# State-space token rows fused with text, linear attention, ternary-weight feed-forward

A Trainium2 kernel in raw Bass, and a series of changes to it. Each change is traced through the code, then its result is given.

The kernel builds 256 token rows per batch from a discretised diagonal state-space model, places 77 text rows after them in a DRAM buffer, and runs decayed linear attention and a quantised feed-forward block over 21 tiles of 16 positions for 8 batches. Five hand-written engine queues share one software pipeline: at step `s` the feed-forward of tile `s`, the attention of tile `s + 1`, the first norm of tile `s + 2` and row generation of tile `s + 4` are in flight. Two set-up steps, two loops and three static steps cover the tiles. The large `arena` buffer holds raw weights and preparation data first and feed-forward data later, and eight PSUM banks are reused. In the steps, semaphores whose thresholds count tiles order the reuse of SBUF and PSUM bytes and the reads of the DRAM rows.

## The inputs

The reference program's inputs, by name, type and shape:

~~~text
x: float32 [8, 256, 64, 2]
txt: float32 [8, 77, 512]
L0_tok_log_dt: float32 [256]
L0_tok_B_ri: float32 [256, 64, 2]
L0_tok_inv_A_real: float32 [256, 64]
L0_tok_A_imag: float32 [256, 64]
L0_attn_w_qkv: float32 [512, 1536]
L0_attn_w_out: float32 [512, 512]
L0_attn_decay_param: float32 [16]
L0_ffn_w1: float32 [2048, 512]
L0_ffn_b1: float32 [2048]
L0_ffn_gamma: float32 [2048]
L0_ffn_beta: float32 [2048]
L0_ffn_w2: float32 [512, 2048]
L0_ffn_b2: float32 [512]
~~~

## The kernel

This version passes the check below.

~~~python
import concourse.bass as bass
from concourse import mybir
from contextlib import ExitStack
P = 128
BATCH = 8
N_ROWS = 256
N_STATE = 64
TXT = 77
D = 512
SEQ = N_ROWS + TXT
HEADS = 16
FF = 2048
STEP_T = P // BATCH
TILES = -(-SEQ // STEP_T)
SEQ_PAD = TILES * STEP_T
ROW_TILES = N_ROWS // STEP_T
LAST_T = SEQ - (TILES - 1) * STEP_T
PAIRS = N_ROWS // 2
TP = STEP_T // 2
LO = 64
HI = D // LO
DC = D // P
FC = FF // P
FG = FF // 512
LN_EPS = 1e-5
QUANT_EPS = 1e-5
DEN_EPS = 1e-6
ROUND = 12582912.0
def early_fusion_kernel(nc, x, txt, log_dt, B_ri, inv_A_real, A_imag, w_qkv, w_out, decay_param,
                        w1, b1, gamma, beta, w2, b2, out):
    f32 = mybir.dt.float32
    bf16 = mybir.dt.bfloat16
    ALU = mybir.AluOpType
    ACT = mybir.ActivationFunctionType
    AX = mybir.AxisListType
    MULT, ADD, SUB, MAX, MIN = ALU.mult, ALU.add, ALU.subtract, ALU.max, ALU.min
    tokens = nc.dram_tensor("token_rows", (BATCH, SEQ_PAD, D), f32, kind="Internal").ap()
    ctx = ExitStack()
    with ctx:
        def sb(name, shape, dt=f32):
            return ctx.enter_context(nc.sbuf_tensor(name, shape, dt))
        def sem(name):
            return ctx.enter_context(nc.semaphore(name))
        wqkv_sb = sb("wqkv_sb", [P, DC, 3 * D])
        wout_sb = sb("wout_sb", [P, DC, D])
        w1T = sb("w1T", [P, DC, FF], bf16)
        w2T = sb("w2T", [P, FC, D], bf16)
        ident = sb("ident", [P, P])
        head_ones = sb("head_ones", [P, P])
        decay_pattern = sb("decay_pattern", [P, D])
        small = sb("small", [P, 96])
        tab = sb("tab", [P, 2, 3, PAIRS, 8])
        coef = sb("coef", [P, 2, PAIRS, BATCH])
        low = sb("low", [P, 2, TP, LO])
        high = sb("high", [P, 2, TP, P])
        kprod = sb("kprod", [P, 2, TP * LO])
        kst = sb("kst", [P, TP * LO])
        h_sb = sb("h_sb", [P, 2, D])
        xn = sb("xn", [P, D])
        xT = sb("xT", [P, DC, P])
        attn_work = sb("attn_work", [P, 4 * 2 * D])
        eqk = attn_work[:, 0:2 * D].rearrange("p (a n) -> p a n", a=2)
        rqk = attn_work[:, 2 * D:4 * D].rearrange("p (a n) -> p a n", a=2)
        kx = attn_work[:, 4 * D:6 * D].rearrange("p (a n) -> p a n", a=2)
        scan = attn_work[:, 6 * D:8 * D].rearrange("p (a n) -> p a n", a=2)
        squares = attn_work[:, 0:2 * 9 * P].rearrange("p (r l n) -> p r l n", r=2, l=9)
        outT = sb("outT", [P, D])
        ones = outT[:, 0:P]
        arena = sb("arena", [P, 2, FC * D])
        w1_raw = arena[:, 0, :]
        w2_raw = arena[:, 1, :]
        g = arena[:, 0, 0:FF]
        y = arena[:, 0, FF:2 * FF]
        z3 = arena[:, 0, 2 * FF:3 * FF]
        yqT = arena[:, 0, 3 * FF:3 * FF + FF // 2].bitcast(bf16).rearrange("p (f n) -> p f n", f=FC)
        b1_bc = arena[:, 1, 0:FF]
        gamma_bc = arena[:, 1, FF:2 * FF]
        beta_bc = arena[:, 1, 2 * FF:3 * FF]
        LATE = 3 * FF
        b2_bc = arena[:, 0, 3 * FF + FF // 2:3 * FF + FF // 2 + D]
        h1 = arena[:, 1, LATE:LATE + 2 * D].rearrange("p (a n) -> p a n", a=2)
        xc = arena[:, 1, LATE + 2 * D:LATE + 3 * D]
        out_sb = arena[:, 1, LATE + 3 * D:LATE + 4 * D]
        xqT = arena[:, 0, 3 * FF + FF // 2 + D:3 * FF + FF // 2 + D + D // 2].bitcast(bf16).rearrange(
            "p (f n) -> p f n", f=DC)
        x_raw = arena[:, 1, 0:2048].rearrange("p (c n) -> p c n", c=BATCH)
        prep = arena[:, 1, 2048:2048 + 3072].rearrange("p (a n) -> p a n", a=2)
        ct = arena[:, 1, 5120:5120 + 2048].rearrange("p (r c n) -> p r c n", r=2, c=BATCH)
        par = high[:, :, :, :].rearrange("p a b c -> p (a b) c")
        p_ia, p_im, p_zp, p_zi, p_1m, p_1p, p_den, p_u, p_v, p_ar, p_ai, p_gr, p_gi = (
            par[:, i, :] for i in range(13))
        b_raw = par[:, 14:16, :].rearrange("p a n -> p (a n)")
        def col(i, n=1):
            return small[:, i:i + n]
        round_up, round_down, neg_half = col(0), col(1), col(2)
        mean1, rstd1, ve1 = col(4, 2), col(6), col(7)
        mean2, rstd2, ve2 = col(8, 2), col(10), col(11)
        mean3, rstd3, ve3 = col(12, 2), col(14), col(15)
        am2, ra2, sc2, am3, ra3, sc3, inv3 = (col(16 + i) for i in range(7))
        r1 = col(23)
        amx2, amx3 = col(24), col(25)
        w_abs, w_mean, w_scale = col(26, 2), col(28, 2), col(30, 2)
        hdt, ldt, ddt = col(32, 2), col(34, 2), col(36, 2)
        dec = col(40, DC)
        dec_e = col(44, DC)
        stats1 = col(48, 6)
        stats2 = col(54, 6)
        stats3 = col(60, 24)
        carry = sb("carry", [P, 2, DC, BATCH])
        banks = [ctx.enter_context(nc.psum_tensor(f"bank{i}", [P, 512], f32)) for i in range(8)]
        ps_t, ps_q, ps_k, ps_v, ps_f0, ps_f1, ps_o, ps_s = banks
        ps_f = [ps_f0, ps_f1]
        par_in = sem("par_in"); x_in = sem("x_in"); wqkv_in = sem("wqkv_in"); wout_in = sem("wout_in")
        w1_in = sem("w1_in"); w2_in = sem("w2_in"); bc_in = sem("bc_in"); txt_in = sem("txt_in")
        dec_in = sem("dec_in"); zero_in = sem("zero_in"); b2_in = sem("b2_in")
        const_done = sem("const_done"); bias_done = sem("bias_done"); dA_out = sem("dA_out"); gp_const = sem("gp_const")
        par_exp = sem("par_exp"); dec_exp = sem("dec_exp")
        ct_ready = sem("ct_ready"); planes_T = sem("planes_T"); planes_out = sem("planes_out")
        tables_ready = sem("tables_ready"); dve_chain = sem("dve_chain"); dec_ready = sem("dec_ready")
        high_clear = sem("high_clear")
        w_abs_done = sem("w_abs_done"); w_sum_done = sem("w_sum_done"); w_ternary = sem("w_ternary")
        wT_done = sem("wT_done"); wT_out = sem("wT_out"); scan_clear = sem("scan_clear")
        low_prod = sem("low_prod"); k_operands = sem("k_operands"); k_mm = sem("k_mm")
        kst_ready = sem("kst_ready"); k_stored = sem("k_stored")
        h_in = sem("h_in"); st1 = sem("st1"); mv1 = sem("mv1"); ve1_ready = sem("ve1_ready")
        rstd1_ready = sem("rstd1_ready")
        xn_ready = sem("xn_ready"); xn_T = sem("xn_T"); xT_ready = sem("xT_ready")
        qkv_done = sem("qkv_done"); exps_ready = sem("exps_ready"); phi_ready = sem("phi_ready")
        kv_ready = sem("kv_ready"); carry_ready = sem("carry_ready"); carried = sem("carried")
        scanned = sem("scanned"); qs_ready = sem("qs_ready"); num_ready = sem("num_ready")
        den_done = sem("den_done"); den_clipped = sem("den_clipped"); dinv_ready = sem("dinv_ready")
        outT_ready = sem("outT_ready"); wout_done = sem("wout_done"); h1_ready = sem("h1_ready")
        st2 = sem("st2"); mv2 = sem("mv2"); ve2_ready = sem("ve2_ready"); rstd2_ready = sem("rstd2_ready")
        xc_ready = sem("xc_ready"); amx2_ready = sem("amx2_ready"); am2_ready = sem("am2_ready")
        ra2_ready = sem("ra2_ready"); sc2_ready = sem("sc2_ready"); z1_ready = sem("z1_ready")
        z1_T = sem("z1_T"); xqT_ready = sem("xqT_ready"); h1b_ready = sem("h1b_ready")
        ff1_done = sem("ff1_done"); gpre_ready = sem("gpre_ready"); gelu_ready = sem("gelu_ready")
        st3 = sem("st3"); mv3 = sem("mv3"); ve3_ready = sem("ve3_ready"); rstd3_ready = sem("rstd3_ready")
        yg_ready = sem("yg_ready"); y_ready = sem("y_ready"); amx3_ready = sem("amx3_ready")
        am3_ready = sem("am3_ready"); ra3_ready = sem("ra3_ready"); sc3_ready = sem("sc3_ready")
        z3_ready = sem("z3_ready"); z3_T = sem("z3_T"); yqT_ready = sem("yqT_ready")
        ff2_done = sem("ff2_done"); out_ready = sem("out_ready"); out_stored = sem("out_stored")
        r1_ready = sem("r1_ready")
        N_KDMA = 16
        K_LEAD = 4
        block = ctx.enter_context(nc.Block())
        def wait_apart(eng, semaphore, value):
            if not is_static(value):
                eng.to_reg(value)
            eng.wait_ge(const_done, 1)
            eng.wait_ge(semaphore, value)
        def all_steps(eng, step):
            with eng.Fori(0, 6) as i:
                step(i * 2, 0, True)
                step(i * 2 + 1, 1, True)
            with eng.Fori(6, 9) as i:
                step(i * 2, 0, False)
                step(i * 2 + 1, 1, False)
            for s in (18, 19, 20):
                step(s, s % 2, False)
        def is_static(v):
            return isinstance(v, int)
        def has(s, ahead):
            return not is_static(s) or 0 <= s + ahead < TILES
        @block.sync
        def _(sp):
            sp.dma_start(ldt, log_dt.rearrange("(q r) -> q r", r=2)).then_inc(par_in, 16)
            sp.dma_start(p_ia, inv_A_real.rearrange("(q r) n -> q (r n)", r=2)).then_inc(par_in, 16)
            sp.dma_start(p_im, A_imag.rearrange("(q r) n -> q (r n)", r=2)).then_inc(par_in, 16)
            sp.dma_start(b_raw, B_ri.rearrange("(q r) n z -> q (r n z)", r=2)).then_inc(par_in, 16)
            sp.dma_start(x_raw, x.rearrange("c (q r) n z -> q c (r n z)", r=2)).then_inc(x_in, 16)
            dp = decay_param.rearrange("(k j) -> j k", j=4)
            with nc.allow_non_contiguous_dma(reason="64 words"):
                for j in range(4):
                    sp.dma_start(dec_e[32 * j:32 * j + 32, :],
                                 dp[j:j + 1, :].to_broadcast([32, DC])).then_inc(dec_in, 16)
            sp.dma_start(wqkv_sb[:, :, :], w_qkv.rearrange("(k p) n -> p k n", p=P)).then_inc(wqkv_in, 16)
            sp.dma_start(w1_raw.rearrange("p (f d) -> p f d", d=D),
                         w1.rearrange("(f p) d -> p f d", p=P)).then_inc(w1_in, 16)
            sp.dma_start(wout_sb[:, :, :], w_out.rearrange("(k p) n -> p k n", p=P)).then_inc(wout_in, 16)
            sp.dma_start(tokens[:, N_ROWS:SEQ, :], txt).then_inc(txt_in, 16)
            sp.wait_ge(gp_const, 1)
            for c in range(BATCH):
                sp.dma_start(tokens[c, SEQ:SEQ_PAD, :], kst[0:SEQ_PAD - SEQ, :]).then_inc(zero_in, 16)
            sp.wait_ge(tables_ready, 1)
            sp.wait_ge(planes_out, 4)
            sp.dma_start(w2_raw.rearrange("p (d f) -> p d f", d=DC),
                         w2.rearrange("(d p) f -> p d f", p=P)).then_inc(w2_in, 16)
            def load_h(t, half):
                sp.dma_start(h_sb[:, half, :],
                             tokens[:, bass.ds(t * STEP_T, STEP_T), :].rearrange("c t f -> c t f")
                             ).then_inc(h_in, 16)
            def store_rows(t):
                sp.wait_ge(kst_ready, t + 1)
                for r in range(2):
                    for c in range(BATCH):
                        src = kst[r * 64 + c * HI:r * 64 + (c + 1) * HI, :].rearrange("a (q b) -> a q b", b=LO)
                        dst = tokens[c, bass.ds(t * STEP_T + r, TP, step=2), :] if is_static(t) else \
                            tokens[c, bass.ds(t * STEP_T, STEP_T), :].rearrange("(q r) l -> r q l", r=2)[r]
                        if is_static(t):
                            dst = tokens[c, t * STEP_T:(t + 1) * STEP_T, :].rearrange(
                                "(q r) l -> r q l", r=2)[r]
                        sp.dma_start(dst.rearrange("q (a b) -> a q b", b=LO), src).then_inc(k_stored, 16)
            def step(s, half, rows):
                if not is_static(s):
                    stored = sp.snap((s + 3) * (16 * N_KDMA))
                    summed = sp.snap(s + 1)
                    sp.wait_ge(const_done, 1)
                if has(s, 2):
                    if not is_static(s) or s >= 0:
                        sp.wait_ge(h1_ready, s + 1 if is_static(s) else summed)
                    if rows:
                        sp.wait_ge(k_stored, stored if not is_static(s) else (s + 3) * (16 * N_KDMA))
                    else:
                        sp.wait_ge(k_stored, ROW_TILES * 16 * N_KDMA)
                    load_h(s + 2, half)
                if rows:
                    store_rows(s + K_LEAD)
                if not is_static(s) or s >= 0:
                    sp.wait_ge(out_ready, s + 1)
                    if not is_static(s) or s < TILES - 1:
                        sp.dma_start(out[:, bass.ds(s * STEP_T, STEP_T), :], out_sb).then_inc(out_stored, 16)
                    else:
                        for c in range(BATCH):
                            sp.dma_start(out[c, (TILES - 1) * STEP_T:SEQ, :],
                                         out_sb[c * STEP_T:c * STEP_T + LAST_T, :]).then_inc(out_stored, 16)
            store_rows(0)
            store_rows(1)
            step(-2, 0, True)
            step(-1, 1, True)
            sp.wait_ge(wT_out, FC)
            sp.dma_start(b2_bc, b2.rearrange("(a n) -> a n", a=1).to_broadcast([P, D])).then_inc(b2_in, 16)
            sp.wait_ge(wT_out, 2 * FC)
            for dst, src in ((b1_bc, b1), (gamma_bc, gamma), (beta_bc, beta)):
                sp.dma_start(dst, src.rearrange("(a n) -> a n", a=1).to_broadcast([P, FF])).then_inc(bc_in, 16)
            sp.wait_ge(txt_in, 16)
            sp.wait_ge(zero_in, 16 * BATCH)
            all_steps(sp, step)
            sp.wait_ge(out_stored, 16 * (TILES - 1 + BATCH))
        @block.gpsimd
        def _(pool):
            nc.gpsimd.memset(kst[:, :], 0.0).then_inc(gp_const, 1)
            nc.gpsimd.memset(ident[:, :], 0.0).then_inc(gp_const, 1)
            nc.gpsimd.memset(neg_half, -0.5).then_inc(gp_const, 1)
            pool.wait_ge(gp_const, 3)
            nc.gpsimd.affine_select(out=ident[:, :], in_=ident[:, :], compare_op=ALU.not_equal, fill=1.0,
                                    base=0, pattern=[[-1, P]], channel_multiplier=1).then_inc(const_done, 1)
            def powers(t):
                q0 = t * TP
                if is_static(t):
                    q = slice(q0, q0 + TP)
                else:
                    q = bass.ds(q0, TP)
                def lo(r):
                    return tab[:, r, 0, q, :].unsqueeze(2).to_broadcast([P, TP, 8, 8])
                def mid(r):
                    return tab[:, r, 1, q, :].unsqueeze(3).to_broadcast([P, TP, 8, 8])
                def co(r):
                    return coef[:, r, q, :].unsqueeze(3).to_broadcast([P, TP, 8, 8])
                def top(r):
                    return tab[:, r, 2, q, :].unsqueeze(2).to_broadcast([P, TP, 8, 8])
                prod = [kprod[:, i, :].rearrange("p (q j i) -> p q j i", j=8, i=8) for i in range(2)]
                n = 14 * t
                for r, (a0, b0, a1, b1_, op) in enumerate(
                        ((mid(0), lo(0), mid(1), lo(1), SUB), (mid(0), lo(1), mid(1), lo(0), ADD))):
                    if not is_static(t) or t > 0 or r > 0:
                        wait_apart(pool, low_prod, n + 3 * r)
                    nc.gpsimd.tensor_tensor(prod[0], a0, b0, MULT).then_inc(low_prod, 1)
                    nc.gpsimd.tensor_tensor(prod[1], a1, b1_, MULT).then_inc(low_prod, 1)
                    wait_apart(pool, low_prod, n + 3 * r + 2)
                    if r == 0 and (not is_static(t) or t > 0):
                        pool.wait_ge(k_mm, t)
                    nc.gpsimd.tensor_tensor(low[:, r, :, :].rearrange("p q (j i) -> p q j i", i=8),
                                            prod[0], prod[1], op).then_inc(low_prod, 1)
            def coefs(t):
                q0 = t * TP
                q = slice(q0, q0 + TP) if is_static(t) else bass.ds(q0, TP)
                def co(r):
                    return coef[:, r, q, :].unsqueeze(3).to_broadcast([P, TP, 8, 8])
                def top(r):
                    return tab[:, r, 2, q, :].unsqueeze(2).to_broadcast([P, TP, 8, 8])
                prod = [kprod[:, i, :].rearrange("p (q j i) -> p q j i", j=8, i=8) for i in range(2)]
                n = 14 * t
                for r, (a0, b0, a1, b1_, op) in enumerate(
                        ((co(0), top(0), co(1), top(1), ADD), (co(1), top(0), co(0), top(1), SUB))):
                    wait_apart(pool, low_prod, n + 6 + 4 * r)
                    nc.gpsimd.tensor_tensor(prod[0], a0, b0, MULT).then_inc(low_prod, 1)
                    nc.gpsimd.tensor_tensor(prod[1], a1, b1_, MULT).then_inc(low_prod, 1)
                    pool.wait_ge(low_prod, n + 6 + 4 * r + 2)
                    for e in range(2):
                        ins = nc.gpsimd.tensor_tensor(
                            high[64 * e:64 * e + 64, r, :, 64 * e:64 * e + 64],
                            kprod[64 * e:64 * e + 64, 0, :].rearrange("p (q j) -> p q j", q=TP),
                            kprod[64 * e:64 * e + 64, 1, :].rearrange("p (q j) -> p q j", q=TP), op)
                        ins.then_inc(low_prod, 1)
                pool.wait_ge(low_prod, n + 14)
                nc.gpsimd.sem_inc(k_operands, 1)
            def rstd(t, ve, ve_sem, dst, dst_sem):
                pool.wait_ge(ve_sem, t + 1)
                nc.gpsimd.tensor_tensor(dst, ve, neg_half, ALU.pow).then_inc(dst_sem, 1)
            def step(s, half, rows):
                if has(s, 2):
                    rstd(s + 2, ve1, ve1_ready, rstd1, rstd1_ready)
                if rows and not (is_static(s) and False):
                    powers(s + K_LEAD)
                if not is_static(s) or s >= 0:
                    rstd(s, ve3, ve3_ready, rstd3, rstd3_ready)
                if rows:
                    coefs(s + K_LEAD)
                if has(s, 1):
                    rstd(s + 1, ve2, ve2_ready, rstd2, rstd2_ready)
                    pool.wait_ge(xc_ready, s + 2)
                    if is_static(s):
                        pool.wait_ge(b2_in, 16)
                    nc.gpsimd.tensor_tensor(h1[:, 1 - half, :], h1[:, 1 - half, :], b2_bc, ADD
                                            ).then_inc(h1b_ready, 1)
            pool.wait_ge(ct_ready, 1)
            pool.wait_ge(planes_T, 1)
            nc.gpsimd.memset(high[:, :, :, :], 0.0).then_inc(high_clear, 1)
            pool.wait_ge(high_clear, 1)
            pool.wait_ge(tables_ready, 1)
            for t in (0, 1):
                powers(t)
                coefs(t)
            step(-2, 0, True)
            step(-1, 1, True)
            all_steps(pool, step)
        @block.scalar
        def _(act):
            act.wait_ge(bias_done, 1)
            act.wait_ge(par_in, 64)
            nc.scalar.activation(ddt, ldt, ACT.Exp).then_inc(par_exp, 1)
            nc.scalar.activation(p_zp, p_ia, ACT.Exp).then_inc(par_exp, 1)
            act.wait_ge(dec_in, 64)
            nc.scalar.activation(dec, dec_e, ACT.Exp, scale=-1.0).then_inc(dec_exp, 1)
            for i, (bank, r, c0) in enumerate(((ps_q, 0, 0), (ps_k, 0, 4), (ps_v, 1, 0), (ps_f0, 1, 4))):
                act.wait_ge(planes_T, i + 2)
                nc.scalar.activation(coef[:, r, :, c0:c0 + 4].rearrange("p q c -> p c q"),
                                     bank[:, :].rearrange("p (c q) -> p c q", c=4), ACT.Copy
                                     ).then_inc(planes_out, 1)
            def w_sum(raw, sem_in, junk, i):
                act.wait_ge(sem_in, 16)
                nc.scalar.activation(junk, raw, ACT.Abs, accum_out=w_abs[:, i:i + 1]).then_inc(w_abs_done, 1)
            def w_evacuate(i0, dst):
                for i in range(i0, i0 + FC):
                    act.wait_ge(wT_done, i + 1)
                    nc.scalar.activation(dst(i - i0), ps_f[i % 2][:, :].rearrange("p (a n) -> p a n", a=4),
                                         ACT.Identity, bias=round_down).then_inc(wT_out, 1)
            def rows_out(t):
                act.wait_ge(k_mm, t + 1)
                if not is_static(t) or t > 0:
                    act.wait_ge(k_stored, t * (16 * N_KDMA))
                else:
                    act.wait_ge(zero_in, 16 * BATCH)
                nc.scalar.activation(kst[:, :], ps_s[:, :], ACT.Copy).then_inc(kst_ready, 1)
            def step(s, half, rows):
                ff = not is_static(s) or s >= 0
                if has(s, 1):
                    t = s + 1
                    act.wait_ge(qkv_done, 3 * t + 3)
                    if not is_static(s) or s >= 0:
                        act.wait_ge(outT_ready, t)
                    for i, src in ((1, ps_k), (0, ps_q)):
                        nc.scalar.activation(eqk[:, i, :], src[:, :], ACT.Exp).then_inc(exps_ready, 1)
                        nc.scalar.activation(rqk[:, i, :], src[:, :], ACT.Relu).then_inc(exps_ready, 1)
                if ff:
                    for j in range(FG):
                        act.wait_ge(gpre_ready, 4 * s + j + 1)
                        nc.scalar.activation(g[:, 512 * j:512 * j + 512], g[:, 512 * j:512 * j + 512],
                                             ACT.Gelu).then_inc(gelu_ready, 1)
                if has(s, 2):
                    t = s + 2
                    act.wait_ge(xn_T, t + 1)
                    if not is_static(s) or t > 0:
                        act.wait_ge(qkv_done, 3 * t)
                    nc.scalar.activation(xT[:, :, :], ps_t[:, :].rearrange("p (a n) -> p a n", a=DC),
                                         ACT.Copy).then_inc(xT_ready, 1)
                if rows:
                    rows_out(s + K_LEAD)
                if ff:
                    act.wait_ge(sc3_ready, s + 1)
                    for j in range(FG):
                        nc.scalar.activation(z3[:, 512 * j:512 * j + 512], y[:, 512 * j:512 * j + 512],
                                             ACT.Identity, bias=round_up, scale=sc3).then_inc(z3_ready, 1)
                    act.wait_ge(ff2_done, s)
                    for j in range(FG):
                        act.wait_ge(z3_T, 4 * s + j + 1)
                        nc.scalar.activation(yqT[:, 4 * j:4 * j + 4, :],
                                             ps_f[j % 2][:, :].rearrange("p (a n) -> p a n", a=4),
                                             ACT.Identity, bias=round_down).then_inc(yqT_ready, 1)
                if has(s, 1):
                    act.wait_ge(z1_T, s + 2)
                    nc.scalar.activation(xqT, ps_t[:, :].rearrange("p (a n) -> p a n", a=DC),
                                         ACT.Identity, bias=round_down).then_inc(xqT_ready, 1)
            w_sum(w1_raw, w1_in, w1T[:, :, :].rearrange("p a n -> p (a n)"), 0)
            rows_out(0)
            rows_out(1)
            w_evacuate(0, lambda f: w1T[:, :, f * P:(f + 1) * P])
            step(-2, 0, True)
            w_sum(w2_raw, w2_in, w2T[:, :, :].rearrange("p a n -> p (a n)"), 1)
            w_evacuate(FC, lambda i: w2T[:, 4 * (i % 4):4 * (i % 4) + 4, (i // 4) * P:(i // 4 + 1) * P])
            step(-1, 1, True)
            all_steps(act, step)
        @block.vector
        def _(dve):
            count = [0]
            def link(ins):
                count[0] += 1
                ins.then_inc(dve_chain, 1)
                dve.wait_ge(dve_chain, count[0])
            V = nc.vector
            link(V.memset(round_up, ROUND))
            V.memset(round_down, -ROUND).then_inc(bias_done, 1)
            link(V.memset(ones, 1.0))
            link(V.memset(head_ones[:, :], 0.0))
            for j in range(4):
                V.memset(head_ones[32 * j:32 * j + 32, 32 * j:32 * j + 32], 1.0)
            dve.wait_ge(par_in, 64)
            dve.wait_ge(par_exp, 2)
            link(V.tensor_scalar(hdt, ddt, 0.5, None, MULT))
            def halves(plane):
                return plane.rearrange("p (r n) -> p r n", r=2)
            hdt_b = hdt.unsqueeze(2).to_broadcast([P, 2, N_STATE])
            link(V.tensor_tensor(halves(p_zp), halves(p_zp), hdt_b, MULT))
            link(V.tensor_tensor(halves(p_zi), halves(p_im), hdt_b, MULT))
            link(V.tensor_scalar(p_1m, p_zp, -1.0, 1.0, MULT, ADD))
            link(V.tensor_scalar(p_1p, p_zp, 1.0, None, ADD))
            link(V.tensor_tensor(p_u, p_1p, p_1p, MULT))
            link(V.tensor_tensor(p_v, p_zi, p_zi, MULT))
            link(V.tensor_tensor(p_den, p_u, p_v, ADD))
            link(V.reciprocal(p_den, p_den))
            link(V.tensor_tensor(p_ar, p_1m, p_1p, MULT))
            link(V.tensor_tensor(p_ar, p_ar, p_v, SUB))
            link(V.tensor_tensor(p_ar, p_ar, p_den, MULT))
            link(V.scalar_tensor_tensor(p_ai, p_zi, 2.0, p_den, MULT, MULT))
            link(V.scalar_tensor_tensor(halves(p_den), halves(p_den), 4.0, hdt_b, MULT, MULT))
            link(V.tensor_tensor(p_1p, p_1p, p_den, MULT))
            link(V.tensor_tensor(p_1m, p_zi, p_den, MULT))
            br = b_raw.rearrange("p (n z) -> p z n", z=2)
            link(V.tensor_tensor(p_u, br[:, 0, :], p_1p, MULT))
            link(V.tensor_tensor(p_v, br[:, 1, :], p_1m, MULT))
            link(V.tensor_tensor(p_gr, p_u, p_v, SUB))
            link(V.tensor_tensor(p_u, br[:, 0, :], p_1m, MULT))
            link(V.tensor_tensor(p_v, br[:, 1, :], p_1p, MULT))
            link(V.tensor_tensor(p_gi, p_u, p_v, ADD))
            dve.wait_ge(x_in, 16)
            cz = x_raw.rearrange("p c (n z) -> p z c n", z=2)
            gr_b = p_gr.unsqueeze(1).to_broadcast([P, BATCH, P])
            gi_b = p_gi.unsqueeze(1).to_broadcast([P, BATCH, P])
            u = [prep[:, i, 0:1024].rearrange("p (c n) -> p c n", c=BATCH) for i in range(2)]
            link(V.tensor_tensor(u[0], cz[:, 0], gr_b, MULT))
            link(V.tensor_tensor(u[1], cz[:, 1], gi_b, MULT))
            link(V.tensor_tensor(ct[:, 0], u[0], u[1], SUB))
            link(V.tensor_tensor(u[0], cz[:, 0], gi_b, MULT))
            link(V.tensor_tensor(u[1], cz[:, 1], gr_b, MULT))
            V.scalar_tensor_tensor(ct[:, 1], u[0], -1.0, u[1], MULT, SUB).then_inc(ct_ready, 1)
            dve.wait_ge(planes_T, 1)
            V.tensor_copy(squares[:, :, 0, :], ps_t[:, 0:2 * P].rearrange("p (r n) -> p r n", r=2)
                          ).then_inc(dA_out, 1)
            dve.wait_ge(dA_out, 1)
            link(V.memset(carry[:, :, :, :], 0.0))
            for i in range(8):
                r0, i0, r1_, i1 = squares[:, 0, i], squares[:, 1, i], squares[:, 0, i + 1], squares[:, 1, i + 1]
                if i == 0:
                    dve.wait_ge(planes_out, 4)
                V.tensor_tensor(prep[:, 0, 0:P], r0, r0, MULT)
                V.tensor_tensor(prep[:, 1, 0:P], i0, i0, MULT)
                link(V.scalar_tensor_tensor(i1, r0, 2.0, i0, MULT, MULT))
                link(V.tensor_tensor(r1_, prep[:, 0, 0:P], prep[:, 1, 0:P], SUB))
            V.memset(tab[:, 0, :, :, 0], 1.0)
            V.memset(tab[:, 1, :, :, 0], 0.0)
            def level(r, k):
                return squares[:, r, k:9:3, :] if k else squares[:, r, 0:7:3, :]
            for r in range(2):
                for b in range(3):
                    last = V.tensor_copy(tab[:, r, b, :, 1], squares[:, r, 3 * b, :])
            link(last)
            for k in (1, 2):
                n = 1 << k
                w = [prep[:, i, 0:3 * P * n].rearrange("p (b q n) -> p b q n", b=3, n=n) for i in range(2)]
                m = [squares[:, r, k:k + 7:3, :].unsqueeze(3).to_broadcast([P, 3, P, n]) for r in range(2)]
                a = [tab[:, r, :, :, 0:n] for r in range(2)]
                V.tensor_tensor(w[0], a[0], m[0], MULT)
                link(V.tensor_tensor(w[1], a[1], m[1], MULT))
                link(V.tensor_tensor(tab[:, 0, :, :, n:2 * n], w[0], w[1], SUB))
                V.tensor_tensor(w[0], a[0], m[1], MULT)
                link(V.tensor_tensor(w[1], a[1], m[0], MULT))
                ins = V.tensor_tensor(tab[:, 1, :, :, n:2 * n], w[0], w[1], ADD)
                if k == 1:
                    link(ins)
            ins.then_inc(tables_ready, 1)
            dve.wait_ge(dec_exp, 1)
            link(V.tensor_scalar(dec, dec, 1.0, None, ADD))
            link(V.reciprocal(dec, dec))
            pat = decay_pattern[:, :].rearrange("p (k c t) -> p k c t", k=DC, c=BATCH)
            link(V.tensor_copy(decay_pattern[:, :].rearrange("p (k n) -> p k n", k=DC),
                               dec.unsqueeze(2).to_broadcast([P, DC, P])))
            link(V.memset(pat[:, :, :, 0], 0.0))
            dve.wait_ge(tables_ready, 1)
            link(V.memset(scan, 0.0))
            def ternary(raw, i):
                dve.wait_ge(w_sum_done, i + 1)
                link(V.tensor_scalar(w_mean[:, i:i + 1], ps_t[:, 0:1], 1.0 / (FF * D), QUANT_EPS, MULT, MAX))
                link(V.reciprocal(w_scale[:, i:i + 1], w_mean[:, i:i + 1]))
                for j in range(4):
                    part = raw[:, 2048 * j:2048 * (j + 1)]
                    link(V.tensor_scalar(part, part, w_scale[:, i:i + 1], ROUND, MULT, ADD))
                    V.tensor_scalar(part, part, ROUND + 1.0, ROUND - 1.0, MIN, MAX).then_inc(w_ternary, 1)
            def norm1(t, half):
                hx = h_sb[:, half, :]
                dve.wait_ge(h_in, 16 * t + 16)
                V.bn_stats(stats1, hx).then_inc(st1, 1)
                wait_apart(dve, st1, t + 1)
                V.bn_aggr(mean1, stats1).then_inc(mv1, 1)
                dve.wait_ge(mv1, t + 1)
                V.tensor_scalar(ve1, mean1[:, 1:2], LN_EPS, None, ADD).then_inc(ve1_ready, 1)
            def norm1_apply(t, half):
                dve.wait_ge(rstd1_ready, t + 1)
                if not is_static(t) or t > 0:
                    dve.wait_ge(xn_T, t)
                V.tensor_scalar(xn[:, :], h_sb[:, half, :], mean1[:, 0:1], rstd1, SUB, MULT
                                ).then_inc(xn_ready, 1)
            def feature_maps(t):
                for n, i in enumerate((1, 0)):
                    dve.wait_ge(exps_ready, 4 * t + 2 * n + 2)
                    V.scalar_tensor_tensor(kx[:, 1, :] if i else eqk[:, 0, :], eqk[:, i, :], 1.0, rqk[:, i, :],
                                           MIN, ADD).then_inc(phi_ready, 1)
                dve.wait_ge(phi_ready, 2 * t + 1)
                V.tensor_tensor(kx[:, 0, :], kx[:, 1, :], ps_v[:, :], MULT).then_inc(kv_ready, 1)
                state = scan.rearrange("p a (k c t) -> p a k c t", k=DC, c=BATCH)
                first = kx.rearrange("p a (k c t) -> p a k c t", k=DC, c=BATCH)
                if not is_static(t) or t > 0:
                    dve.wait_ge(scanned, 2 * t)
                for a in range(2):
                    V.tensor_tensor(carry[:, a, :, :], state[:, a, :, :, STEP_T - 1],
                                    dec.unsqueeze(2).to_broadcast([P, DC, BATCH]), MULT).then_inc(carry_ready, 1)
                dve.wait_ge(kv_ready, t + 1)
                for a in range(2):
                    dve.wait_ge(carry_ready, 2 * t + 1 + a)
                    V.tensor_tensor(first[:, a, :, :, 0], first[:, a, :, :, 0], carry[:, a, :, :], ADD
                                    ).then_inc(carried, 1)
                for a in (1, 0):
                    dve.wait_ge(carried, 2 * t + 2)
                    V.tensor_tensor_scan(scan[:, a, :], decay_pattern[:, :], kx[:, a, :], 0.0, MULT, ADD
                                         ).then_inc(scanned, 1)
                dve.wait_ge(phi_ready, 2 * t + 2)
                dve.wait_ge(scanned, 2 * t + 1)
                V.tensor_tensor(rqk[:, 0, :], eqk[:, 0, :], scan[:, 1, :], MULT).then_inc(qs_ready, 1)
                dve.wait_ge(scanned, 2 * t + 2)
                V.tensor_tensor(eqk[:, 0, :], eqk[:, 0, :], scan[:, 0, :], MULT).then_inc(num_ready, 1)
            def divide(t):
                dve.wait_ge(den_done, t + 1)
                V.tensor_scalar(rqk[:, 1, :], ps_k[:, :], DEN_EPS, None, MAX).then_inc(den_clipped, 1)
                dve.wait_ge(den_clipped, t + 1)
                V.reciprocal(rqk[:, 1, :], rqk[:, 1, :]).then_inc(dinv_ready, 1)
                dve.wait_ge(dinv_ready, t + 1)
                dve.wait_ge(num_ready, t + 1)
                if not is_static(t) or t > 0:
                    dve.wait_ge(wout_done, t)
                V.tensor_tensor(outT[:, :], eqk[:, 0, :], rqk[:, 1, :], MULT).then_inc(outT_ready, 1)
            def residual1(t, half):
                dve.wait_ge(wout_done, t + 1)
                V.tensor_tensor(h1[:, half, :], h_sb[:, half, :], ps_o[:, :], ADD).then_inc(h1_ready, 1)
                dve.wait_ge(h1_ready, t + 1)
                V.bn_stats(stats2, h1[:, half, :]).then_inc(st2, 1)
                wait_apart(dve, st2, t + 1)
                V.bn_aggr(mean2, stats2).then_inc(mv2, 1)
                dve.wait_ge(mv2, t + 1)
                V.tensor_scalar(ve2, mean2[:, 1:2], LN_EPS, None, ADD).then_inc(ve2_ready, 1)
            def quantise1(t, half):
                dve.wait_ge(rstd2_ready, t + 1)
                if not is_static(t) or t > 0:
                    dve.wait_ge(z1_T, t)
                V.tensor_scalar(xc, h1[:, half, :], mean2[:, 0:1], rstd2, SUB, MULT).then_inc(xc_ready, 1)
                dve.wait_ge(xc_ready, t + 1)
                V.tensor_reduce(amx2, xc, AX.X, MAX, apply_absolute_value=True).then_inc(amx2_ready, 1)
                dve.wait_ge(amx2_ready, t + 1)
                V.tensor_scalar(am2, amx2, QUANT_EPS, None, MAX).then_inc(am2_ready, 1)
                dve.wait_ge(am2_ready, t + 1)
                V.reciprocal(ra2, am2).then_inc(ra2_ready, 1)
                V.tensor_scalar(r1, am2, w_mean[:, 0:1], 1.0 / 127.0, MULT, MULT).then_inc(r1_ready, 1)
                dve.wait_ge(ra2_ready, t + 1)
                V.tensor_scalar(sc2, ra2, 127.0, None, MULT).then_inc(sc2_ready, 1)
                dve.wait_ge(sc2_ready, t + 1)
                V.tensor_scalar(xc, xc, sc2, ROUND, MULT, ADD).then_inc(z1_ready, 1)
            def bias1(t):
                if is_static(t) or True:
                    dve.wait_ge(r1_ready, t + 1)
                for j in range(FG):
                    dve.wait_ge(ff1_done, 4 * t + j + 1)
                    V.scalar_tensor_tensor(g[:, 512 * j:512 * j + 512], ps_f[j % 2][:, :], r1,
                                           b1_bc[:, 512 * j:512 * j + 512], MULT, ADD).then_inc(gpre_ready, 1)
            def norm3(t):
                for j in range(FG):
                    dve.wait_ge(gelu_ready, 4 * t + j + 1)
                    V.bn_stats(stats3[:, 6 * j:6 * j + 6], g[:, 512 * j:512 * j + 512]).then_inc(st3, 1)
                wait_apart(dve, st3, 4 * t + 4)
                V.bn_aggr(mean3, stats3).then_inc(mv3, 1)
                dve.wait_ge(mv3, t + 1)
                V.tensor_scalar(ve3, mean3[:, 1:2], LN_EPS, None, ADD).then_inc(ve3_ready, 1)
                dve.wait_ge(z3_ready, 4 * t)
                V.scalar_tensor_tensor(y, g, mean3[:, 0:1], gamma_bc, SUB, MULT).then_inc(yg_ready, 1)
            def quantise3(t):
                dve.wait_ge(rstd3_ready, t + 1)
                dve.wait_ge(yg_ready, t + 1)
                V.scalar_tensor_tensor(y, y, rstd3, beta_bc, MULT, ADD).then_inc(y_ready, 1)
                dve.wait_ge(y_ready, t + 1)
                V.tensor_reduce(amx3, y, AX.X, MAX, apply_absolute_value=True).then_inc(amx3_ready, 1)
                dve.wait_ge(amx3_ready, t + 1)
                V.tensor_scalar(am3, amx3, QUANT_EPS, None, MAX).then_inc(am3_ready, 1)
                dve.wait_ge(am3_ready, t + 1)
                V.reciprocal(ra3, am3).then_inc(ra3_ready, 1)
                V.tensor_scalar(inv3, am3, w_mean[:, 1:2], 1.0 / 127.0, MULT, MULT)
                dve.wait_ge(ra3_ready, t + 1)
                V.tensor_scalar(sc3, ra3, 127.0, None, MULT).then_inc(sc3_ready, 1)
            def residual2(t, half):
                dve.wait_ge(ff2_done, t + 1)
                dve.wait_ge(sc3_ready, t + 1)
                dve.wait_ge(h1b_ready, t + 1)
                dve.wait_ge(out_stored, 16 * t)
                V.scalar_tensor_tensor(out_sb, ps_o[:, :], inv3, h1[:, half, :], MULT, ADD
                                       ).then_inc(out_ready, 1)
            def step(s, half, rows):
                ff = not is_static(s) or s >= 0
                if has(s, 1):
                    feature_maps(s + 1)
                if ff:
                    bias1(s)
                if has(s, 2):
                    norm1(s + 2, half)
                if has(s, 1):
                    divide(s + 1)
                if has(s, 2):
                    norm1_apply(s + 2, half)
                if ff:
                    norm3(s)
                if has(s, 1):
                    residual1(s + 1, 1 - half)
                if ff:
                    quantise3(s)
                if has(s, 1):
                    quantise1(s + 1, 1 - half)
                if ff:
                    residual2(s, half)
            ternary(w1_raw, 0)
            step(-2, 0, True)
            ternary(w2_raw, 1)
            dve.wait_ge(wT_out, 2 * FC)
            step(-1, 1, True)
            dve.wait_ge(bc_in, 48)
            dve.wait_ge(b2_in, 16)
            all_steps(dve, step)
        @block.tensor
        def _(pe):
            def T(dst, src):
                return nc.tensor.transpose(dst, src, ident[:, :])
            pe.wait_ge(const_done, 1)
            pe.wait_ge(ct_ready, 1)
            T(ps_t[:, 0:P], p_ar)
            T(ps_t[:, P:2 * P], p_ai).then_inc(planes_T, 1)
            for bank, r, c0 in ((ps_q, 0, 0), (ps_k, 0, 4), (ps_v, 1, 0), (ps_f0, 1, 4)):
                for c in range(4):
                    ins = T(bank[:, c * P:(c + 1) * P], ct[:, r, c0 + c, :])
                ins.then_inc(planes_T, 1)
            def w_total(i):
                pe.wait_ge(w_abs_done, i + 1)
                nc.tensor.matmul(ps_t[:, 0:1], ones, w_abs[:, i:i + 1], start=True, stop=True
                                 ).then_inc(w_sum_done, 1)
            def w_transpose(i, raw, order):
                for n in range(FC):
                    pe.wait_ge(w_ternary, 4 * i + order(n)[0] + 1)
                    if FC * i + n >= 2:
                        pe.wait_ge(wT_out, FC * i + n - 1)
                    for a in range(4):
                        ins = T(ps_f[n % 2][:, a * P:(a + 1) * P], raw[:, order(n)[1 + a]:order(n)[1 + a] + P])
                    ins.then_inc(wT_done, 1)
            def rows_mm(t):
                pe.wait_ge(k_operands, t + 1)
                if not is_static(t) or t > 0:
                    pe.wait_ge(kst_ready, t)
                for q in range(TP):
                    for r in range(2):
                        ins = nc.tensor.matmul(ps_s[:, q * LO:(q + 1) * LO], high[:, r, q, :], low[:, r, q, :],
                                               start=(r == 0), stop=(r == 1))
                ins.then_inc(k_mm, 1)
            def project(t):
                pe.wait_ge(xT_ready, t + 1)
                for bank, w0 in ((ps_k, D), (ps_q, 0), (ps_v, 2 * D)):
                    if not is_static(t) or t > 0:
                        if bank is ps_k:
                            pe.wait_ge(den_clipped, t)
                        elif bank is ps_q:
                            pe.wait_ge(exps_ready, 4 * t)
                        else:
                            pe.wait_ge(kv_ready, t)
                    for f in range(DC):
                        for k in range(DC):
                            ins = nc.tensor.matmul(bank[:, f * P:(f + 1) * P],
                                                   wqkv_sb[:, k, w0 + f * P:w0 + (f + 1) * P], xT[:, k, :],
                                                   start=(k == 0), stop=(k == DC - 1))
                    ins.then_inc(qkv_done, 1)
            def step(s, half, rows):
                ff = not is_static(s) or s >= 0
                if ff:
                    pe.wait_ge(xqT_ready, s + 1)
                    pe.wait_ge(yqT_ready, 4 * s)
                    for j in range(FG):
                        if j >= 2:
                            pe.wait_ge(gpre_ready, 4 * s + j - 1)
                        for k in range(DC):
                            ins = nc.tensor.matmul(ps_f[j % 2][:, :], xqT[:, k, :],
                                                   w1T[:, k, 512 * j:512 * j + 512],
                                                   start=(k == 0), stop=(k == DC - 1))
                        ins.then_inc(ff1_done, 1)
                if has(s, 1):
                    pe.wait_ge(qs_ready, s + 2)
                    pe.wait_ge(exps_ready, 4 * (s + 1) + 2)
                    nc.tensor.matmul(ps_k[:, :], head_ones[:, :], rqk[:, 0, :], start=True, stop=True
                                     ).then_inc(den_done, 1)
                if has(s, 2):
                    pe.wait_ge(xn_ready, s + 3)
                    if ff or (is_static(s) and s == -1 and False):
                        pe.wait_ge(xqT_ready, s + 1)
                    for k in range(DC):
                        ins = T(ps_t[:, k * P:(k + 1) * P], xn[:, k * P:(k + 1) * P])
                    ins.then_inc(xn_T, 1)
                if has(s, 1):
                    pe.wait_ge(outT_ready, s + 2)
                    if ff:
                        pe.wait_ge(out_ready, s)
                    for k in range(DC):
                        ins = nc.tensor.matmul(ps_o[:, :], outT[:, k * P:(k + 1) * P], wout_sb[:, k, :],
                                               start=(k == 0), stop=(k == DC - 1))
                    ins.then_inc(wout_done, 1)
                if rows:
                    rows_mm(s + K_LEAD)
                if has(s, 2):
                    project(s + 2)
                if ff:
                    for j in range(FG):
                        pe.wait_ge(z3_ready, 4 * s + j + 1)
                        if j < 2:
                            pe.wait_ge(gpre_ready, 4 * s + 3 + j)
                        else:
                            pe.wait_ge(yqT_ready, 4 * s + j - 1)
                        for a in range(4):
                            f = 4 * j + a
                            ins = T(ps_f[j % 2][:, a * P:(a + 1) * P], z3[:, f * P:(f + 1) * P])
                        ins.then_inc(z3_T, 1)
                    if has(s, 1):
                        pe.wait_ge(h1_ready, s + 2)
                    for f in range(FC):
                        if f % 4 == 0:
                            pe.wait_ge(yqT_ready, 4 * s + f // 4 + 1)
                        ins = nc.tensor.matmul(ps_o[:, :], yqT[:, f, :], w2T[:, f, :],
                                               start=(f == 0), stop=(f == FC - 1))
                    ins.then_inc(ff2_done, 1)
                if has(s, 1):
                    pe.wait_ge(z1_ready, s + 2)
                    if has(s, 2):
                        pe.wait_ge(xT_ready, s + 3)
                    for k in range(DC):
                        ins = T(ps_t[:, k * P:(k + 1) * P], xc[:, k * P:(k + 1) * P])
                    ins.then_inc(z1_T, 1)
            pe.wait_ge(planes_out, 4)
            pe.wait_ge(dA_out, 1)
            w_total(0)
            rows_mm(0)
            rows_mm(1)
            w_transpose(0, w1_raw, lambda n: (n // 4, *(n * D + a * P for a in range(4))))
            pe.wait_ge(wqkv_in, 16)
            pe.wait_ge(wout_in, 16)
            step(-2, 0, True)
            w_total(1)
            w_transpose(1, w2_raw, lambda n: (n // 4, *((n // 4) * FF + (4 * (n % 4) + a) * P for a in range(4))))
            step(-1, 1, True)
            all_steps(pe, step)
_INS = ['x', 'txt', 'L0_tok_log_dt', 'L0_tok_B_ri', 'L0_tok_inv_A_real', 'L0_tok_A_imag', 'L0_attn_w_qkv',
        'L0_attn_w_out', 'L0_attn_decay_param', 'L0_ffn_w1', 'L0_ffn_b1', 'L0_ffn_gamma', 'L0_ffn_beta',
        'L0_ffn_w2', 'L0_ffn_b2']
_OUTS = [((8, 333, 512), 'float32')]
def kernel(**inputs):
    import numpy as _np
    import concourse.bacc as _bacc
    from concourse import mybir as _mybir
    from concourse.bass_utils import run_bass_kernel_spmd as _run
    nc = _bacc.Bacc("TRN2", target_bir_lowering=False, num_devices=1)
    arrays, args = {}, []
    for name in _INS:
        a = _np.ascontiguousarray(inputs[name])
        arrays[f"in_{name}_dram"] = a
        args.append(nc.dram_tensor(f"in_{name}_dram", a.shape, _mybir.dt.from_np(a.dtype), kind="ExternalInput").ap())
    for i, (shape, dtype) in enumerate(_OUTS):
        dt = _mybir.dt.from_np(_np.dtype(dtype))
        args.append(nc.dram_tensor(f"out_{i}_dram", shape, dt, kind="ExternalOutput").ap())
    early_fusion_kernel(nc, *args)
    r = _run(nc, [arrays], core_ids=[0])
    got = tuple(r.results[0][f"out_{i}_dram"] for i in range(len(_OUTS)))
    return got[0]
~~~

## The check

Each version is built for the chip and then run in the instruction-level simulator with its race detector on. The run must end, and the outputs must be finite and agree with the reference within bounds. A version can fail by a data race (a PSUM bank conflict among them), a semaphore race, a deadlock, NaN or inf, wrong values, a read of memory that it has not written, or a refusal by the build. The simulator fills memory that was never written with NaN and refuses most reads of bytes that still belong to an earlier tile.

## Change 1, to the kernel above

~~~diff
--- before.py
+++ after.py
@@ -204,11 +204,9 @@
             def step(s, half, rows):
                 if not is_static(s):
                     stored = sp.snap((s + 3) * (16 * N_KDMA))
-                    summed = sp.snap(s + 1)
-                    sp.wait_ge(const_done, 1)
                 if has(s, 2):
                     if not is_static(s) or s >= 0:
-                        sp.wait_ge(h1_ready, s + 1 if is_static(s) else summed)
+                        sp.wait_ge(h1_ready, s + 1)
                     if rows:
                         sp.wait_ge(k_stored, stored if not is_static(s) else (s + 3) * (16 * N_KDMA))
                     else:
~~~

In the sync engine's `step`, the change drops the `summed` snapshot and the `const_done` wait, and passes `s + 1` directly to the `h1_ready` wait. Two things are to be checked: whether the `h1_ready` wait still compares against `s + 1` in every loop pass before `load_h` overwrites that half of `h_sb`, and whether nothing the sync queue issues in `step` relies on its own wait for `const_done`.

In a loop pass `s` is `i * 2` or `i * 2 + 1`, so `s + 1` is 2i+1 or 2i+2. The same step already hands that expression to a wait directly: `sp.wait_ge(out_ready, s + 1)`. `h1_ready` rises once per tile, on the add in `residual1` that reads `h_sb[:, half, :]`. `load_h(s + 2, half)` refills half s % 2, which held tile s. The last reader of tile s there is its `residual1`, which raises the count to s + 1. The statistics and normalising reads of tile s come earlier in that tile's chain. The load is therefore held until the half is free, in every pass.

`const_done` is raised by the `affine_select` that finishes `ident`. The transfers in `step` move `tokens` to `h_sb`, `kst` to `tokens` and `out_sb` to `out`, and keep their `k_stored`, `kst_ready` and `out_ready` waits. The queue has also passed `sp.wait_ge(tables_ready, 1)`. The vector engine raises that after `planes_T`, which the tensor engine raises after `pe.wait_ge(const_done, 1)`. The count is already 1 when `step` starts, so the dropped wait ordered nothing.

Verdict: it passes the check.

Result: the version passed the check.

## Change 2, to the kernel above

~~~diff
--- before.py
+++ after.py
@@ -149,8 +149,13 @@
                 eng.to_reg(value)
             eng.wait_ge(const_done, 1)
             eng.wait_ge(semaphore, value)
+        def wait_reuse(eng, semaphore, value):
+            if not is_static(value) or value > 0:
+                eng.wait_ge(semaphore, value)
         def all_steps(eng, step):
-            with eng.Fori(0, 6) as i:
+            step(0, 0, True)
+            step(1, 1, True)
+            with eng.Fori(1, 6) as i:
                 step(i * 2, 0, True)
                 step(i * 2 + 1, 1, True)
             with eng.Fori(6, 9) as i:
@@ -382,7 +387,7 @@
                     for j in range(FG):
                         nc.scalar.activation(z3[:, 512 * j:512 * j + 512], y[:, 512 * j:512 * j + 512],
                                              ACT.Identity, bias=round_up, scale=sc3).then_inc(z3_ready, 1)
-                    act.wait_ge(ff2_done, s)
+                    wait_reuse(act, ff2_done, s)
                     for j in range(FG):
                         act.wait_ge(z3_T, 4 * s + j + 1)
                         nc.scalar.activation(yqT[:, 4 * j:4 * j + 4, :],
@@ -598,7 +603,7 @@
                 V.bn_aggr(mean3, stats3).then_inc(mv3, 1)
                 dve.wait_ge(mv3, t + 1)
                 V.tensor_scalar(ve3, mean3[:, 1:2], LN_EPS, None, ADD).then_inc(ve3_ready, 1)
-                dve.wait_ge(z3_ready, 4 * t)
+                wait_reuse(dve, z3_ready, 4 * t)
                 V.scalar_tensor_tensor(y, g, mean3[:, 0:1], gamma_bc, SUB, MULT).then_inc(yg_ready, 1)
             def quantise3(t):
                 dve.wait_ge(rstd3_ready, t + 1)
@@ -617,7 +622,7 @@
                 dve.wait_ge(ff2_done, t + 1)
                 dve.wait_ge(sc3_ready, t + 1)
                 dve.wait_ge(h1b_ready, t + 1)
-                dve.wait_ge(out_stored, 16 * t)
+                wait_reuse(dve, out_stored, 16 * t)
                 V.scalar_tensor_tensor(out_sb, ps_o[:, :], inv3, h1[:, half, :], MULT, ADD
                                        ).then_inc(out_ready, 1)
             def step(s, half, rows):
@@ -703,7 +708,7 @@
                 ff = not is_static(s) or s >= 0
                 if ff:
                     pe.wait_ge(xqT_ready, s + 1)
-                    pe.wait_ge(yqT_ready, 4 * s)
+                    wait_reuse(pe, yqT_ready, 4 * s)
                     for j in range(FG):
                         if j >= 2:
                             pe.wait_ge(gpre_ready, 4 * s + j - 1)
@@ -727,7 +732,7 @@
                 if has(s, 1):
                     pe.wait_ge(outT_ready, s + 2)
                     if ff:
-                        pe.wait_ge(out_ready, s)
+                        wait_reuse(pe, out_ready, s)
                     for k in range(DC):
                         ins = nc.tensor.matmul(ps_o[:, :], outT[:, k * P:(k + 1) * P], wout_sb[:, k, :],
                                                start=(k == 0), stop=(k == DC - 1))
~~~

The change runs steps 0 and 1 as static calls ahead of a loop that now starts at 1, and sends five waits through `wait_reuse`, which emits none for a static value of zero. Two things are to be checked: whether each wait skipped at step 0 guards a buffer with no earlier user, and whether every other wait in the two static steps gets a threshold the build accepts and producers reach.

At step 0 the five waits ask `ff2_done`, `z3_ready`, `out_stored`, `yqT_ready` and `out_ready` for 0, which any semaphore meets at once. The first feed-forward tile is tile 0, so `y`, `yqT` and `out_sb` have only the raw weights beneath them. The vector queue passed `dve.wait_ge(wT_out, 2 * FC)`, 32 evacuations, before writing `y` or `out_sb`, and `yqT` follows its `sc3_ready`. For `ps_f`, `xqT_ready` at 1 descends from `z1_ready`, issued behind that same wait. For `ps_o`, `outT_ready` at 2 follows the vector queue's `h1_ready` wait for tile 0, so the bank has been read. The skipped waits guarded nothing.

At step 1 the five thresholds are 1, 4, 16, 4 and 1, which is what step 0 produces. The sync thresholds on `k_stored` are 768 and 1024, against 1024 and 1280 from stores already issued, 256 per tile. `h1_ready` is asked for 1 and 2. The pool's static `b2_in` wait needs 16, which one load supplies. The loops then run steps 2 to 11 and 12 to 17, so all 21 steps run once.

Verdict: it passes the check.

Result: the version passed the check.

## Change 3, to the kernel above

~~~diff
--- before.py
+++ after.py
@@ -462,7 +462,7 @@
             for i in range(8):
                 r0, i0, r1_, i1 = squares[:, 0, i], squares[:, 1, i], squares[:, 0, i + 1], squares[:, 1, i + 1]
                 if i == 0:
-                    dve.wait_ge(planes_out, 4)
+                    dve.wait_ge(planes_out, 5)
                 V.tensor_tensor(prep[:, 0, 0:P], r0, r0, MULT)
                 V.tensor_tensor(prep[:, 1, 0:P], i0, i0, MULT)
                 link(V.scalar_tensor_tensor(i1, r0, 2.0, i0, MULT, MULT))
~~~

The change raises the threshold of the vector engine's `planes_out` wait, ahead of the first squaring pass, from 4 to 5. Two things are to be checked: whether the writes to `prep` and `squares` behind this wait touch no bytes another engine still reads, and whether `planes_out` receives at least five increments from instructions that do not themselves depend on this wait.

`prep` is columns 2048 to 5119 of `arena[:, 1]`, and `squares` is the first 2304 columns of `attn_work`. The tensor engine at this stage reads `ct`, columns 5120 to 7167, and the scalar copies read PSUM banks into `coef`. The vector engine's own earlier reads of `prep` fed `ct`, and `planes_T` at 1 already follows `ct_ready`. The writes to `prep` and `squares` therefore touch no bytes that another engine still reads.

`planes_out` rises in the scalar loop over `ps_q`, `ps_k`, `ps_v` and `ps_f0`: four entries, one `.then_inc(planes_out, 1)` each, so its final value is 4. `dve.wait_ge(planes_out, 5)` sits in the vector queue before the squaring, so `ins.then_inc(tables_ready, 1)` is never issued.

The pool stops at `pool.wait_ge(tables_ready, 1)` and raises no `k_operands`. The tensor engine stops in `rows_mm(0)` on `k_operands` at 1, the scalar engine in `rows_out(0)` on `k_mm` at 1, and sync on `tables_ready`. The scalar queue is past its four copies, so the fifth count never arrives and every queue stands still.

Verdict: it deadlocks.

Result: the version deadlocked.

~~~text
DeadlockException: Deadlock detected!
simulate(): machine quiescent with 54 timeline(s) still parked — deadlock:
  core 0 I-1374: parked on SemWait { wait: SyncWait { sync_type: semaphore, id: 119, ant_name: Some("planes_out"), wait_mode: sem_ge_imm, wait_value: Some(5), wait_reg: None }, receive_overhead_ns: 7 }
  core 0 I-1375: parked on DeviceAcquire { device: Engine { engine: DVE, component: WAIT_STAGE }, role: OTHER, parts: DeviceParts { mask: 65535, mode: 0 } }
  core 0 I-1376: parked on DeviceAcquire { device: Engine { engine: DVE, component: WAIT_STAGE }, role: OTHER, parts: DeviceParts { mask: 65535, mode: 0 } }
  core 0 I-1378: parked on DeviceAcquire { device: Engine { engine: DVE, component: WAIT_STAGE }, role: OTHER, parts: DeviceParts { mask: 65535, mode: 0 } }
[cut]
~~~

## Change 4, to the kernel above

~~~diff
--- before.py
+++ after.py
@@ -183,7 +183,7 @@
             for c in range(BATCH):
                 sp.dma_start(tokens[c, SEQ:SEQ_PAD, :], kst[0:SEQ_PAD - SEQ, :]).then_inc(zero_in, 16)
             sp.wait_ge(tables_ready, 1)
-            sp.wait_ge(planes_out, 4)
+            sp.wait_ge(planes_out, 5)
             sp.dma_start(w2_raw.rearrange("p (d f) -> p d f", d=DC),
                          w2.rearrange("(d p) f -> p d f", p=P)).then_inc(w2_in, 16)
             def load_h(t, half):
~~~

The change raises the threshold of the sync engine's `planes_out` wait, ahead of the `w2_raw` load, from 4 to 5. Two things are to be checked: whether `planes_out` receives at least five increments from work that does not depend on the sync queue passing this point, and whether the load into `w2_raw` starts only after the last reads of `x_raw`, `prep` and `ct`, which share its bytes.

The scalar loop over `ps_q`, `ps_k`, `ps_v` and `ps_f0` raises `planes_out` once per bank, after `planes_T` reaches 2, 3, 4 and 5. None of these copies needs sync past this point, and together they make 4. `sp.wait_ge(planes_out, 5)` asks for one more than the four entries give, so the sync queue stops here.

`w2_raw` covers all of `arena[:, 1]`. `x_raw` and `prep` are last read by vector work at or before `tables_ready`. `ct` is last read by the transposes that raise `planes_T` to 5, which the fourth copy waits for. The load cannot start early; it never starts at all.

Behind it in the queue stand `store_rows(0)` and every `load_h`. The scalar engine copies tile 0 into `kst`, then `rows_out(1)` waits for `k_stored` at 256, which only tile 0's 16 stores can supply. `w_evacuate` lies after it, so the tensor engine stops in `w_transpose` on `wT_out` at 1. The vector engine stops in `norm1(0)` on `h_in` at 16, and the pool on `ve1_ready`. All four depend on sync, and sync waits for a count whose producer has finished: a deadlock.

Verdict: it deadlocks.

Result: the version deadlocked.

~~~text
DeadlockException: Deadlock detected!
simulate(): machine quiescent with 27 timeline(s) still parked — deadlock:
  core 0 I-1480: parked on SemWait { wait: SyncWait { sync_type: semaphore, id: 135, ant_name: Some("h_in"), wait_mode: sem_ge_imm, wait_value: Some(16), wait_reg: None }, receive_overhead_ns: 7 }
  core 0 I-1482: parked on DeviceAcquire { device: Engine { engine: DVE, component: WAIT_STAGE }, role: OTHER, parts: DeviceParts { mask: 65535, mode: 0 } }
  core 0 I-2437: parked on DeviceAcquire { device: Engine { engine: PE, component: WAIT_STAGE }, role: OTHER, parts: DeviceParts { mask: 65535, mode: 0 } }
  core 0 I-2437: parked on SemWait { wait: SyncWait { sync_type: semaphore, id: 128, ant_name: Some("wT_out"), wait_mode: sem_ge_imm, wait_value: Some(1), wait_reg: None }, receive_overhead_ns: 29 }
[cut]
~~~

## Change 5, on top of change 1

~~~diff
--- before.py
+++ after.py
@@ -202,13 +202,11 @@
                                 "(q r) l -> r q l", r=2)[r]
                         sp.dma_start(dst.rearrange("q (a b) -> a q b", b=LO), src).then_inc(k_stored, 16)
             def step(s, half, rows):
-                if not is_static(s):
-                    stored = sp.snap((s + 3) * (16 * N_KDMA))
                 if has(s, 2):
                     if not is_static(s) or s >= 0:
                         sp.wait_ge(h1_ready, s + 1)
                     if rows:
-                        sp.wait_ge(k_stored, stored if not is_static(s) else (s + 3) * (16 * N_KDMA))
+                        sp.wait_ge(k_stored, (s + 3) * (16 * N_KDMA))
                     else:
                         sp.wait_ge(k_stored, ROW_TILES * 16 * N_KDMA)
                     load_h(s + 2, half)
@@ -262,10 +260,10 @@
                 for r, (a0, b0, a1, b1_, op) in enumerate(
                         ((mid(0), lo(0), mid(1), lo(1), SUB), (mid(0), lo(1), mid(1), lo(0), ADD))):
                     if not is_static(t) or t > 0 or r > 0:
-                        wait_apart(pool, low_prod, n + 3 * r)
+                        pool.wait_ge(low_prod, n + 3 * r)
                     nc.gpsimd.tensor_tensor(prod[0], a0, b0, MULT).then_inc(low_prod, 1)
                     nc.gpsimd.tensor_tensor(prod[1], a1, b1_, MULT).then_inc(low_prod, 1)
-                    wait_apart(pool, low_prod, n + 3 * r + 2)
+                    pool.wait_ge(low_prod, n + 3 * r + 2)
                     if r == 0 and (not is_static(t) or t > 0):
                         pool.wait_ge(k_mm, t)
                     nc.gpsimd.tensor_tensor(low[:, r, :, :].rearrange("p q (j i) -> p q j i", i=8),
~~~

The change passes `(s + 3) * (16 * N_KDMA)` directly to the sync engine's `k_stored` wait instead of a snapshot, and replaces both `wait_apart` calls in `powers` with plain `wait_ge`. Two things are to be checked: whether the `k_stored` threshold is right in every loop pass before `load_h` reads `tokens`, and whether the plain `low_prod` waits in `powers` still order every reuse of `kprod`.

`store_rows` issues 2 × 8 = 16 transfers per tile, each adding 16, so a tile adds 256 to `k_stored`. `load_h(s + 2, half)` needs tiles 0 to s + 2, which is (s + 3) × 256: 768 at step 0 and 3584 at step 11. `rows_out` already passes such a product directly in `act.wait_ge(k_stored, t * (16 * N_KDMA))`. Stores of tile s + 3 may be in flight at this wait, but they were issued only after `kst_ready` reached s + 4. `rows_out(s + 3)` had first waited for (s + 3) × 256, when nothing later had been issued. A later tile's early counts therefore cannot stand in for a missing one.

Each tile adds 14 to `low_prod`: 6 in `powers` and 8 in `coefs`, with `n = 14 * t`. The wait at `n` covers all earlier reads of `kprod`, `n + 3` covers the first combine into `low`, and `n + 2` and `n + 5` cover each pair of products. The thresholds are unchanged. What left is a `const_done` wait and a register load. `tables_ready`, which the pool has already awaited, follows the tensor engine's own `const_done` wait, so every reuse stays ordered.

Verdict: it passes the check.

Result: the version passed the check.

## Change 6, to the kernel above

~~~diff
--- before.py
+++ after.py
@@ -149,8 +149,13 @@
                 eng.to_reg(value)
             eng.wait_ge(const_done, 1)
             eng.wait_ge(semaphore, value)
+        def wait_reuse(eng, semaphore, value):
+            if not is_static(value) or value > 0:
+                eng.wait_ge(semaphore, value)
         def all_steps(eng, step):
-            with eng.Fori(0, 6) as i:
+            step(0, 0, True)
+            step(1, 1, True)
+            with eng.Fori(1, 6) as i:
                 step(i * 2, 0, True)
                 step(i * 2 + 1, 1, True)
             with eng.Fori(6, 9) as i:
~~~

The change runs steps 0 and 1 as static calls ahead of the first loop in `all_steps`, which now starts at 1, and defines a helper `wait_reuse` that nothing calls. Two things are to be checked: whether the static steps and the shortened loops cover each step once with the same buffer halves, and whether every wait whose threshold becomes a literal at step 0, such as `out_stored` at `16 * t`, is legal.

`TILES` is 333 divided by 16 and rounded up, 21. Steps 0 and 1 are static with halves 0 and 1, `eng.Fori(1, 6)` gives steps 2 to 11, `eng.Fori(6, 9)` gives 12 to 17, and the tuple gives 18, 19 and 20. Each step occurs once, with half s % 2. `rows` is true for steps 0 to 11, so `s + K_LEAD` runs over tiles 4 to 15 after the set-up has made 0 to 3. All five queues call the same `all_steps`, so they agree. Guards such as `not is_static(s) or s >= 0` are true for 0 and 1, so the same work is issued.

The thresholds that become a literal zero at step 0 belong to `ff2_done`, `z3_ready`, `out_stored`, `yqT_ready` and `out_ready`. A `wait_ge` at 0 is an ordinary comparison that a semaphore meets from its starting value, and the loop's first pass compared against 0 as well. For `out_sb`, the raw weights under it are settled by `dve.wait_ge(wT_out, 2 * FC)`. At step 1 the five thresholds are 1, 4, 16, 4 and 1, which step 0 supplies. Every wait is met.

Verdict: it passes the check.

Result: the version passed the check.
